# Cross-attention row maxima: negated maximum computed, transposed and loaded in two halves by key-head group

A Trainium2 kernel in raw Bass, reviewed for correctness before it was run.

## The reference

~~~python
import numpy as np
import jax
import jax.numpy as jnp
def _softmax(x, axis=-1):
    return jax.nn.softmax(x, axis=axis)
def _gelu(x):
    return jax.nn.gelu(x, approximate=True)
def _silu(x):
    return jax.nn.silu(x)
def _sigmoid(x):
    return jax.nn.sigmoid(x)
def _layernorm(x, axis=-1, eps=1e-05):
    m = jnp.mean(x, axis=axis, keepdims=True)
    v = jnp.var(x, axis=axis, keepdims=True)
    return (x - m) / jnp.sqrt(v + eps)
def _scatter_add(tgt, idx, src, axis=0):
    return tgt.at[idx].add(src)
def _segment_sum(src, seg, n):
    return jax.ops.segment_sum(src, seg, n)
kernel_name = 'mk_decoder_preln_d1_seqx_r4_fbe79a'
def setup_inputs(seed: int=0):
    np.random.seed(seed)
    _w = jnp.asarray
    def _rec_inputs():
        import jax
        import jax.numpy as jnp
        _rk = jax.random.key(seed)
        x = 7.22e-05 + 1 * jax.random.normal(jax.random.fold_in(_rk, 1), (8, 256, 512), jnp.float32)
        _lenS = 256 - jax.random.randint(jax.random.fold_in(_rk, 7), (8,), 0, max(1, 256 // 4) + 1, jnp.int32)
        _lenS2 = 256 - jax.random.randint(jax.random.fold_in(_rk, 8), (8,), 0, max(1, 256 // 4) + 1, jnp.int32)
        _ctx_512P = jax.random.normal(jax.random.fold_in(_rk, 11), (8, 16, 128), jnp.float32)
        _ctx_512c = jax.random.dirichlet(jax.random.fold_in(_rk, 511), 0.3 * jnp.ones((16,), jnp.float32), (8, 256))
        _ctx_512t = jnp.einsum('bsk,bkd->bsd', _ctx_512c, _ctx_512P)
        _ctx_512t = _ctx_512t * jax.lax.rsqrt(jnp.mean(jnp.square(_ctx_512t)) + 1e-12) * 0.953939
        ctx_512 = -0.000514642 + 1.00011 * (_ctx_512t + 0.3 * jax.random.normal(jax.random.fold_in(_rk, 611), (8, 256, 128), jnp.float32))
        return (x, ctx_512)
    x, ctx_512 = _rec_inputs()
    def _L0_attn_setup():
        import jax, jax.numpy as jnp
        import numpy as np
        DIM = 512
        HID = 1024
        H = 64
        P = HID // H
        N = 128
        G = 1
        K = 4
        Q = 128
        CONV_DIM = HID + 2 * G * N
        D_IN = 2 * HID + 2 * G * N + H
        EPS = 1e-05
        def _causal_conv_silu(xBC, w):
            kern = w.T[:, None, :]
            y = jax.lax.conv_general_dilated(xBC, kern, window_strides=(1,), padding=[(K - 1, 0)], dimension_numbers=('NHC', 'HIO', 'NHC'), feature_group_count=xBC.shape[-1])
            return y * jax.nn.sigmoid(y)
        def _ssm(x, W_in, conv_w, dt_bias, A_log, D, norm_w, W_out):
            Bsz, L, _ = x.shape
            zxbcdt = x @ W_in.T
            z = zxbcdt[..., :HID]
            xBC = zxbcdt[..., HID:HID + CONV_DIM]
            dt_raw = zxbcdt[..., HID + CONV_DIM:]
            xBC = _causal_conv_silu(xBC, conv_w)
            xs = xBC[..., :HID].reshape(Bsz, L, H, P)
            rep = H // G
            Bh = jnp.repeat(xBC[..., HID:HID + G * N].reshape(Bsz, L, G, N), rep, axis=2)
            Ch = jnp.repeat(xBC[..., HID + G * N:].reshape(Bsz, L, G, N), rep, axis=2)
            dt = jax.nn.softplus(dt_raw + dt_bias)
            A = -jnp.exp(A_log)
            nc = L // Q
            a = (dt * A).reshape(Bsz, nc, Q, H)
            cum = jnp.cumsum(a, axis=2)
            xs_c = xs.reshape(Bsz, nc, Q, H, P)
            dtc = dt.reshape(Bsz, nc, Q, H)
            Bc = Bh.reshape(Bsz, nc, Q, H, N)
            Cc = Ch.reshape(Bsz, nc, Q, H, N)
            diff = cum[:, :, :, None, :] - cum[:, :, None, :, :]
            tril = jnp.tril(jnp.ones((Q, Q), bool))[None, None, :, :, None]
            Lmat = jnp.exp(jnp.where(tril, diff, -jnp.inf))
            CB = jnp.einsum('bcihn,bcjhn->bcijh', Cc, Bc)
            M = CB * Lmat * dtc[:, :, None, :, :]
            Yd = jnp.einsum('bcijh,bcjhp->bcihp', M, xs_c)
            wdec = jnp.exp(cum[:, :, -1:, :] - cum) * dtc
            states = jnp.einsum('bcqh,bcqhn,bcqhp->bchpn', wdec, Bc, xs_c)
            chunk_decay = jnp.exp(cum[:, :, -1, :])
            def step(S, inp):
                dec, st = inp
                return (S * dec[..., None, None] + st, S)
            S0 = jnp.zeros((Bsz, H, P, N), x.dtype)
            _, Sprev = jax.lax.scan(step, S0, (chunk_decay.transpose(1, 0, 2), states.transpose(1, 0, 2, 3, 4)))
            Sprev = Sprev.transpose(1, 0, 2, 3, 4)
            Yoff = jnp.einsum('bcqh,bcqhn,bchpn->bcqhp', jnp.exp(cum), Cc, Sprev)
            y = (Yd + Yoff).reshape(Bsz, L, H, P) + D[None, None, :, None] * xs
            y = y.reshape(Bsz, L, HID)
            yz = y * (z * jax.nn.sigmoid(z))
            yn = yz * jax.lax.rsqrt(jnp.mean(yz * yz, axis=-1, keepdims=True) + EPS) * norm_w
            return yn @ W_out.T
        key = jax.random.key(seed)
        k = jax.random.split(key, 6)
        return {'x': jax.random.normal(k[0], (2, 1024, DIM), jnp.float32), 'W_in': jax.random.normal(k[1], (D_IN, DIM), jnp.float32) * DIM ** (-0.5), 'conv_w': jax.random.normal(k[2], (CONV_DIM, K), jnp.float32) * K ** (-0.5), 'dt_bias': jax.random.uniform(k[3], (H,), jnp.float32, minval=0.001, maxval=0.1), 'A_log': jnp.log(jax.random.uniform(k[4], (H,), jnp.float32, minval=1.0, maxval=16.0)), 'D': jnp.ones((H,), jnp.float32), 'norm_w': jnp.ones((HID,), jnp.float32), 'W_out': jax.random.normal(k[5], (DIM, HID), jnp.float32) * HID ** (-0.5)}
    _L0_attn_all = _L0_attn_setup()
    _L0_attn_in = {k: v for k, v in _L0_attn_all.items() if k in ('W_in', 'conv_w', 'dt_bias', 'A_log', 'D', 'norm_w', 'W_out')}
    del _L0_attn_all
    def _L0_xattn_setup():
        import jax, jax.numpy as jnp
        import numpy as np
        B, S, E = (2, 512, 512)
        QH, KVH = (32, 8)
        D = E // QH
        G = QH // KVH
        DROPOUT = 1.0
        key = jax.random.key(seed)
        k1, k2, k3 = jax.random.split(key, 3)
        q = jax.random.normal(k1, (B, S, E), dtype=jnp.float32)
        k = jax.random.normal(k2, (B, S, E // G), dtype=jnp.float32)
        v = jax.random.normal(k3, (B, S, E // G), dtype=jnp.float32)
        return {'q': q, 'k': k, 'v': v}
    _L0_xattn_all = _L0_xattn_setup()
    _L0_xattn_in = {k: v for k, v in _L0_xattn_all.items() if k in ()}
    del _L0_xattn_all
    def _L0_ffn_setup():
        import jax, jax.numpy as jnp
        import numpy as np
        TOP_K = 2
        key = jax.random.key(seed)
        ks = jax.random.split(key, 4)
        G, S, F, E, H = (4, 512, 512, 8, 512)
        return {'x': jax.random.normal(ks[0], (G, S, F), dtype=jnp.float32), 'router_logits': jax.random.normal(ks[1], (F, E), dtype=jnp.float32) * 0.02, 'gating_einsum': jax.random.normal(ks[2], (E, 2, H, F), dtype=jnp.float32) * 0.02, 'linear': jax.random.normal(ks[3], (E, H, F), dtype=jnp.float32) * 0.02, 'per_expert_scale': jnp.ones((E,), dtype=jnp.float32), 'router_scale': jnp.ones((F,), dtype=jnp.float32)}
    _L0_ffn_all = _L0_ffn_setup()
    _L0_ffn_in = {k: v for k, v in _L0_ffn_all.items() if k in ('router_logits', 'gating_einsum', 'linear', 'per_expert_scale', 'router_scale')}
    del _L0_ffn_all
    return {'x': x, 'ctx_512': ctx_512, 'L0_attn_W_in': _L0_attn_in['W_in'], 'L0_attn_conv_w': _L0_attn_in['conv_w'], 'L0_attn_dt_bias': _L0_attn_in['dt_bias'], 'L0_attn_A_log': _L0_attn_in['A_log'], 'L0_attn_D': _L0_attn_in['D'], 'L0_attn_norm_w': _L0_attn_in['norm_w'], 'L0_attn_W_out': _L0_attn_in['W_out'], 'L0_ffn_router_logits': _L0_ffn_in['router_logits'], 'L0_ffn_gating_einsum': _L0_ffn_in['gating_einsum'], 'L0_ffn_linear': _L0_ffn_in['linear'], 'L0_ffn_per_expert_scale': _L0_ffn_in['per_expert_scale'], 'L0_ffn_router_scale': _L0_ffn_in['router_scale']}
def reference(x, ctx_512, L0_attn_W_in, L0_attn_conv_w, L0_attn_dt_bias, L0_attn_A_log, L0_attn_D, L0_attn_norm_w, L0_attn_W_out, L0_ffn_router_logits, L0_ffn_gating_einsum, L0_ffn_linear, L0_ffn_per_expert_scale, L0_ffn_router_scale):
    import jax
    import jax.numpy as jnp
    def _L0_attn_ref(x, W_in, conv_w, dt_bias, A_log, D, norm_w, W_out):
        import jax, jax.numpy as jnp
        import numpy as np
        DIM = 512
        HID = 1024
        H = 64
        P = HID // H
        N = 128
        G = 1
        K = 4
        Q = 128
        CONV_DIM = HID + 2 * G * N
        D_IN = 2 * HID + 2 * G * N + H
        EPS = 1e-05
        def _causal_conv_silu(xBC, w):
            kern = w.T[:, None, :]
            y = jax.lax.conv_general_dilated(xBC, kern, window_strides=(1,), padding=[(K - 1, 0)], dimension_numbers=('NHC', 'HIO', 'NHC'), feature_group_count=xBC.shape[-1])
            return y * jax.nn.sigmoid(y)
        def _ssm(x, W_in, conv_w, dt_bias, A_log, D, norm_w, W_out):
            Bsz, L, _ = x.shape
            zxbcdt = x @ W_in.T
            z = zxbcdt[..., :HID]
            xBC = zxbcdt[..., HID:HID + CONV_DIM]
            dt_raw = zxbcdt[..., HID + CONV_DIM:]
            xBC = _causal_conv_silu(xBC, conv_w)
            xs = xBC[..., :HID].reshape(Bsz, L, H, P)
            rep = H // G
            Bh = jnp.repeat(xBC[..., HID:HID + G * N].reshape(Bsz, L, G, N), rep, axis=2)
            Ch = jnp.repeat(xBC[..., HID + G * N:].reshape(Bsz, L, G, N), rep, axis=2)
            dt = jax.nn.softplus(dt_raw + dt_bias)
            A = -jnp.exp(A_log)
            nc = L // Q
            a = (dt * A).reshape(Bsz, nc, Q, H)
            cum = jnp.cumsum(a, axis=2)
            xs_c = xs.reshape(Bsz, nc, Q, H, P)
            dtc = dt.reshape(Bsz, nc, Q, H)
            Bc = Bh.reshape(Bsz, nc, Q, H, N)
            Cc = Ch.reshape(Bsz, nc, Q, H, N)
            diff = cum[:, :, :, None, :] - cum[:, :, None, :, :]
            tril = jnp.tril(jnp.ones((Q, Q), bool))[None, None, :, :, None]
            Lmat = jnp.exp(jnp.where(tril, diff, -jnp.inf))
            CB = jnp.einsum('bcihn,bcjhn->bcijh', Cc, Bc)
            M = CB * Lmat * dtc[:, :, None, :, :]
            Yd = jnp.einsum('bcijh,bcjhp->bcihp', M, xs_c)
            wdec = jnp.exp(cum[:, :, -1:, :] - cum) * dtc
            states = jnp.einsum('bcqh,bcqhn,bcqhp->bchpn', wdec, Bc, xs_c)
            chunk_decay = jnp.exp(cum[:, :, -1, :])
            def step(S, inp):
                dec, st = inp
                return (S * dec[..., None, None] + st, S)
            S0 = jnp.zeros((Bsz, H, P, N), x.dtype)
            _, Sprev = jax.lax.scan(step, S0, (chunk_decay.transpose(1, 0, 2), states.transpose(1, 0, 2, 3, 4)))
            Sprev = Sprev.transpose(1, 0, 2, 3, 4)
            Yoff = jnp.einsum('bcqh,bcqhn,bchpn->bcqhp', jnp.exp(cum), Cc, Sprev)
            y = (Yd + Yoff).reshape(Bsz, L, H, P) + D[None, None, :, None] * xs
            y = y.reshape(Bsz, L, HID)
            yz = y * (z * jax.nn.sigmoid(z))
            yn = yz * jax.lax.rsqrt(jnp.mean(yz * yz, axis=-1, keepdims=True) + EPS) * norm_w
            return yn @ W_out.T
        return _ssm(x, W_in, conv_w, dt_bias, A_log, D, norm_w, W_out)
    def _L0_xattn_ref(q, k, v):
        import jax, jax.numpy as jnp
        import numpy as np
        B, S, E = (2, 512, 512)
        QH, KVH = (32, 8)
        D = E // QH
        G = QH // KVH
        DROPOUT = 1.0
        b, s, _ = q.shape
        qh = q.reshape(b, s, KVH, G, D).transpose(0, 2, 3, 1, 4)
        kh = k.reshape(b, s, KVH, D).transpose(0, 2, 1, 3)
        vh = v.reshape(b, s, KVH, D).transpose(0, 2, 1, 3)
        scale = 1.0 / jnp.sqrt(jnp.float32(D))
        scores = jnp.einsum('bkgsd,bktd->bkgst', qh, kh) * scale
        attn = jax.nn.softmax(scores, axis=-1) / DROPOUT
        out = jnp.einsum('bkgst,bktd->bkgsd', attn, vh)
        return out.transpose(0, 3, 1, 2, 4).reshape(b, s, E)
    def _L0_ffn_ref(x, router_logits, gating_einsum, linear, per_expert_scale, router_scale):
        import jax, jax.numpy as jnp
        import numpy as np
        TOP_K = 2
        G, S, F = x.shape
        E = router_logits.shape[-1]
        H = linear.shape[1]
        k = TOP_K
        dtype = x.dtype
        var = jnp.mean(jnp.square(x.astype(jnp.float32)), axis=-1, keepdims=True)
        router_input = x * jax.lax.rsqrt(var + 1e-06).astype(dtype)
        root_size = jax.lax.rsqrt(jnp.array(F, dtype=dtype))
        router_input = router_input * root_size * router_scale.astype(dtype)
        logits = jnp.einsum('gsd,de->gse', router_input, router_logits.astype(dtype))
        logits32 = logits.astype(jnp.float32)
        probs = jax.nn.softmax(logits32, axis=-1)
        _, choices = jax.lax.approx_max_k(logits32, k=k)
        indicator = jax.nn.one_hot(choices, E, dtype=probs.dtype).sum(axis=-2)
        renorm = jnp.sum(indicator * probs, axis=-1, keepdims=True)
        renorm = jnp.where(renorm > 0.0, renorm, 1.0)
        weights = probs / renorm
        x_flat = x.reshape((-1, F))
        batch_size = G * S
        choices_flat = choices.ravel()
        xs_order = choices_flat.argsort()
        xs_reverse_argsort = xs_order.argsort()
        xs_indices = jnp.repeat(jnp.arange(batch_size), k)[xs_order]
        sorted_xs = x_flat[xs_indices, :]
        choices_oh = jax.nn.one_hot(choices, num_classes=E, dtype=jnp.int32)
        tokens_per_expert = jnp.sum(choices_oh, axis=(0, 1, 2))
        combine_weights = (choices_oh.astype(jnp.float32) * jnp.expand_dims(weights, axis=2)).sum(axis=-1).astype(weights.dtype)
        w_gate = jnp.transpose(gating_einsum, (0, 3, 1, 2)).reshape(E, F, 2 * H)
        gate_out = jax.lax.ragged_dot(sorted_xs, w_gate.astype(dtype), group_sizes=tokens_per_expert)
        gate_out = gate_out.reshape(gate_out.shape[0], 2, H)
        activation = jax.nn.gelu(gate_out[:, 0, :]) * gate_out[:, 1, :]
        expert_outputs = jax.lax.ragged_dot(activation, linear.astype(dtype), group_sizes=tokens_per_expert)
        expert_indices = jnp.repeat(jnp.arange(E), tokens_per_expert, total_repeat_length=expert_outputs.shape[0])
        expert_outputs = expert_outputs * per_expert_scale.astype(expert_outputs.dtype)[expert_indices, None]
        out = expert_outputs[xs_reverse_argsort].reshape((G, S, k, -1))
        out = jnp.einsum('blkd,blk->bld', out, combine_weights, preferred_element_type=out.dtype)
        return out
    x = x + _L0_attn_ref(_layernorm(x, axis=-1), L0_attn_W_in, L0_attn_conv_w, L0_attn_dt_bias, L0_attn_A_log, L0_attn_D, L0_attn_norm_w, L0_attn_W_out)
    x = x + _L0_xattn_ref(_layernorm(x, axis=-1), ctx_512, ctx_512)
    x = x + _L0_ffn_ref(_layernorm(x, axis=-1), L0_ffn_router_logits, L0_ffn_gating_einsum, L0_ffn_linear, L0_ffn_per_expert_scale, L0_ffn_router_scale)
    return x
_drawn_inputs = setup_inputs
def setup_inputs(seed=0):
    import zlib
    import numpy as np
    out = dict(_drawn_inputs(seed))
    spreads = {'L0_attn_D': (1.0, 0.2),
     'L0_attn_norm_w': (1.0, 0.2),
     'L0_ffn_per_expert_scale': (1.0, 0.6),
     'L0_ffn_router_scale': (1.0, 0.6)}
    factors = {'L0_attn_dt_bias': 5.565, 'L0_ffn_router_logits': 2.932}
    for name, (base, spread) in spreads.items():
        noise = np.random.default_rng([zlib.crc32(name.encode()), seed]).standard_normal(out[name].shape)
        drawn = base * np.exp(spread * noise) if base else spread * noise
        out[name] = jnp.asarray(drawn.astype(out[name].dtype))
    for name, factor in factors.items():
        out[name] = (out[name] * factor).astype(out[name].dtype)
    return out
~~~

## The kernel before

This version passed the check below.

Parts that the change does not touch are left out, as marked.

~~~python
from contextlib import ExitStack
import concourse.bass as bass
import numpy as np
from concourse import mybir
F32 = mybir.dt.float32
BF16 = mybir.dt.bfloat16
F16 = mybir.dt.float16
I32 = mybir.dt.int32
ALU = mybir.AluOpType
ACT = mybir.ActivationFunctionType
AX = mybir.AxisListType
P = 128
NB, L, DIM = 8, 256, 512
TPB = L // P
NT = NB * TPB
KD = DIM // P
HID, NH, HP, NS = 1024, 64, 16, 128
CONV = HID + 2 * NS
NCZ, NCX = HID // P, CONV // P
TAPS = 4
HG = 4
NG = NH // HG
DROWS = 3 * (NG + HG)
QH, KVH, DH = 32, 8, 16
SLOT = 64
NE, EH = 8, 512
MT = (2 * NT * P + NE * (P - 1)) // P
WR = 4
LN_EPS, RMS_EPS, ROUTER_EPS = 1e-5, 1e-5, 1e-6
NPR = QH // 2
PARTS = 3 * DH
NHALF = NG // 2
PER_B = TPB * NG
UNITS = [(b, c, hf) for b in range(NB) for c in range(TPB) for hf in range(2)]
NS_STEPS = len(UNITS) * NHALF
PAIRS = [4, 0, 1, 2, 3]
ITEMS = [(kh, par, t, quad) for kh in range(2) for par in range(2) for t in range(TPB) for quad in range(4)]
ODD = [(quad + par) % 2 for kh, par, t, quad in ITEMS]
LEAD = 5
NORMED = [(0, 2, -44, 0), (2, 4, -43, 1), (4, 8, 4, 2), (8, 16, 37, 5)]
ROUTED = [(3, 0, 8), (5, 8, 12), (6, 12, 14), (7, 14, 16)]
ROUND = 1.5 * 2.0 ** 23 * P
def sweeps():
    left = [[(t, k) for t in range(TPB) for k in range(KVH)] for odd in range(2)]
    order = []
    for p in range(len(ITEMS)):
        odd = 1 - ODD[(p - LEAD) % len(ITEMS)]
        order.append((*left[odd].pop(0), odd))
    return order
SWEEPS = sweeps()
class Steps:
    def __init__(self, e, sem):
        self.e, self.sem, self.n = e, sem, 0
    def settle(self, instruction):
        self.n += 1
        instruction.then_inc(self.sem, 1)
        self.e.wait_ge(self.sem, self.n)
def numbered(order):
    seen, nth = {}, {}
    for piece in order:
        seen[piece[0]] = nth[piece] = seen.get(piece[0], 0) + 1
    return nth
# ... lines 63 to 144 left out
DMA_ONLY = {"freed", "mixed", "cum_out", "cum_in", "ctx_in", "n_out", "router_in", "first_expert", "r_store", "out_in", "c_weight_out", "keep_warm"}
def bank_use(stage, *key):
# ... lines 147 to 155 left out
    if stage == "product":
        group = (key[0] // len(ITEMS), key[0] % len(ITEMS) // 8)
        return ("pv", *group), ("pv_copy", *group)
    read_by = {"k_turn": "k_copy", "n_turn": "n_copy", "pv_turn": "pv_out", "r_turn": "r_copy", "r_logit": "r_keep", "c_count": "c_slots", "max": "max_fold", "xn_turn": "xn_copy", "dt": "dt_exp", "dt_turn": "dt_tok", "cb": "cb_mask", "x_turn": "xdt", "state": "state_copy",
               "expand": "expand_copy", "carry": "carried", "ones": "rstat"}
    return ((stage, *key), (read_by[stage], *key)) if stage in read_by else None
def shared_banks(order, size, use):
    at = {piece: n for n, piece in enumerate(order)}
    bank, opened_after, last = {}, {}, [None] * size
    for n, piece in enumerate(order):
        used = use(*piece)
        if used and used[0] not in bank:
            k = min(range(size), key=lambda i: -1 if last[i] is None else at[last[i]])
            if last[k] is not None:
                assert at[last[k]] < n, (piece, last[k])
                opened_after[piece] = last[k]
            bank[used[0]], last[k] = k, used[1]
    return bank, opened_after
def attention_slots():
# ... lines 175 to 177 left out
    n = len(ITEMS)
    for i in range(-n - LEAD, NB * n + 4):
        if 0 <= i < NB * n:
            put(i, ("score", i))
        if -n <= i + LEAD < (NB - 1) * n:
            put(i, ("max", (i + LEAD) // n + 1, (i + LEAD) % n))
        if 0 <= i - 1 < NB * n:
            put(i, ("exponent", i - 1))
        if -n <= i - 1 + LEAD < (NB - 1) * n:
            put(i, ("max_fold", (i - 1 + LEAD) // n + 1, (i - 1 + LEAD) % n))
        if 0 <= i - 3 < NB * n and (i - 3) % 4 == 3:
            put(i, ("product", i - 3))
    for b in range(NB):
        r = n * (b - 2)
        if b:
            put(r - 12, ("ctx_in", b))
        if b and b % 2 == 0:
            for t in range(2 * TPB):
                put(r + t, ("q_bn", b * TPB + t))
            put(r + 4, ("q_stats", b // 2))
            put(r + 5, *[("q_newton", b // 2, i) for i in range(3)])
        for t in range(TPB):
            if b:
                put(r + 2 + 2 * t, ("k_hi", b, t), ("k_lo", b, t))
                put(r + 10 + 4 * t, ("q", b, t))
                put(r + 11 + 4 * t, ("q_hi", b, t), ("q_lo", b, t), ("q_dup", b, t))
            put(r + (10 if b else 16) + 2 * t, ("k_turn", b, t))
            put(r + (10 + 1 if b else 17) + 2 * t, ("k_copy", b, t))
            put(r + 15 + 5 * t, ("q_turn", b, t, 0))
            put(r + 17 + 5 * t, ("q_copy_v", b, t, 0), ("q_turn", b, t, 1))
            put(r + 19 + 5 * t, ("q_copy_s", b, t, 1))
            put(n * (b - 1) + 6 + t, ("v_in", b, t))
        put(n * (b - 1) + n - LEAD + 1, ("nmax", b), ("n_turn", b))
        put(n * (b - 1) + n - LEAD + 2, ("n_copy", b), ("n_out", b))
        if b == 1:
            put(2, ("first_expert",))
        for g in range(4):
            at = n * b + 8 * g + 7
            put(at + 5, ("pv_copy", b, g))
            put(at + 6, ("pv_turn", b, g))
            put(at + 8, ("pv_out", b, g))
        f = n * (b + 1)
        put(f + 8, ("attend", b))
        if b == NB - 1:
            continue
        late = 7 if b == NB - 2 else 0
        put(f + 12, ("r_stats", b), ("r_newton", b))
        for t in range(TPB):
            put(f + 16 + late + 2 * t, ("r_xn", b, t), ("r_store", b, t))
            put(f + 20 + late, ("out_in", b, t))
            put(f + 17 + late + 2 * t, ("r_turn", b, t))
            put(f + 18 + late + 2 * t, ("r_copy", b, t))
# ... lines 230 to 268 left out
def layer_kernel(nc, A, out):
    x_rows = A["x"].rearrange("b s d -> (b s) d").rearrange("(t p) d -> p t d", p=P)
    ctx_rows = A["ctx_512"].rearrange("b s d -> (b s) d").rearrange("(t p) d -> p t d", p=P)
    tokens = nc.dram_tensor("normed_tokens", [(NT + 1) * P, DIM + NE], F32).ap()
    cum_dram = [nc.dram_tensor(f"cum_scratch{i}", [3, NH, TPB, P], BF16).ap() for i in range(2)]
# ... lines 274 to 276 left out
    ORDER, MIXER = whole_order()
    nth = numbered([("a_exp",)] + ORDER)
    with ExitStack() as top:
        semaphore = lambda name: top.enter_context(nc.semaphore(name))
        piece_done = {stage: semaphore(stage) for stage in sorted({piece[0] for piece in nth} - DMA_ONLY)}
        def done(*piece):
            return piece_done[piece[0]], nth[piece]
        tensor_step, vector_step, scalar_step, gpsimd_step = (semaphore(f"{n}_step") for n in ("tensor", "vector", "scalar", "gpsimd"))
        load_ident, load_const, load_r, load_m = (semaphore(f"load_{n}") for n in ("ident", "const", "router", "moe"))
        load_x = [semaphore(f"load_x{i}") for i in range(3)]
        load_w = {kind: semaphore(f"load_w_{kind}") for kind in ("dt", "xbc", "z", "out")}
        store_cum, load_ctx, load_max = (semaphore(n) for n in ("store_cum", "load_ctx", "load_max"))
        load_cum = [semaphore(f"load_cum{c}") for c in range(TPB)]
        store_tokens = [semaphore(f"store_tokens{i}") for i in range(2)]
        store_weights = semaphore("store_weights")
        load_e = [semaphore(f"load_e{i}") for i in range(WR)]
        def sb(stack, name, shape, dt=F32):
            return stack.enter_context(nc.sbuf_tensor(name, shape, dt))
        def bank(stack, name):
            return stack.enter_context(nc.psum_tensor(name, [P, 512], F32))
        x_sb = sb(top, "x_sb", [P, NT, DIM])
        ident = sb(top, "ident", [P, P])
        ident16 = sb(top, "ident16", [P, P], F16)
        xn = sb(top, "xn", [P, DIM])
        a_xn = [sb(top, "a_xn0", [P, DIM]), xn]
# ... lines 302 to 305 left out
        xbc = [sb(top, "xbc0", [P, NCX, L])]
        as_heads = lambda a: a.rearrange("p c t -> p (c t)").bitcast(F16).rearrange("p (h s) -> p h s", s=SLOT)
        as_ctx = lambda a: a.rearrange("p (t k d) -> p t k d", t=TPB, k=KVH)
        q_st = [as_heads(xnT[0][:, :, :]), as_heads(xbc[0][:, 0:4, :])]
        k_st = [as_heads(xbc[0][:, 4 + 2 * t:6 + 2 * t, :]).rearrange("p (k two) s -> p k two s", two=2) for t in range(TPB)]
        ctx = [as_ctx(xbc[0][:, 8 + i, :]) for i in range(2)]
        with ExitStack() as st:
# ... lines 313 to 341 left out
            LT = sb(st, "LT", [P, TPB, NG // 2, P], BF16)
            RT = sb(st, "RT", [P, TPB, HG * P], BF16)
# ... lines 344 to 354 left out
        work = lambda *use: work_ps[work_bank[use]]
        work16 = lambda *use: work(*use)[:, :].bitcast(F16)
        score_ps = decay_ps
        heads_of = lambda hf: slice(hf * NH // 2, (hf + 1) * NH // 2)
        mixed = lambda s: ("mix_v" if s % 2 else "mix_g", s)
        logit = sb(top, "logit", [P, NT, NE])
# ... lines 361 to 368 left out
        out_init = semaphore("out_init")
        with ExitStack() as st:
            w_e = sb(st, "w_e", [P, WR, KD, 2 * EH + DIM])
        with ExitStack() as st:
# ... lines 373 to 379 left out
            counts = sb(st, "counts", [P, 4, NE])
            slot_of = sb(st, "slot_of", [P, 2, NT])
            rounded = sb(st, "rounded", [P, 2, NT])
            tile_of = sb(st, "tile_of", [P, 2, NT])
            place_of = sb(st, "place_of", [P, 2, NT])
            neg_mean = sb(st, "neg_mean", [P, TPB])
            last_rows = sb(st, "last_rows", [P, 3, 2, TPB])
            places = [[sb(st, f"place{c}_{t}", [P, P], F16) for t in range(NT)] for c in range(2)]
            own_tile = [sb(st, f"own_tile{i}", [P, NT, MT], F16) for i in range(2)]
            unfilled = sb(st, "unfilled", [P, MT])
            ids = sb(st, "ids", [P, MT], mybir.dt.uint32)
            row_w = sb(st, "row_w", [P, MT])
            picked_w = sb(st, "picked_w", [P, 2, NE])
        with ExitStack() as st:
            sb(st, "room_for_first_expert", [P, 1, KD, 2 * EH + DIM])
            v_aug = [sb(st, f"v_aug{i}", [P, TPB, KVH, 32]) for i in range(2)]
            maxes = [sb(st, f"maxes{i}", [P, TPB, QH]) for i in range(2)]
            nmax = [sb(st, f"nmax{i}", [P, TPB, QH], F16) for i in range(2)]
            nmaxT = [sb(st, f"nmaxT{i}", [QH, L], F16) for i in range(2)]
            ctx.append(sb(st, "ctx2", [P, TPB, KVH, DH]))
            qT = [sb(st, f"qT{i}", [P, NPR, L], F16) for i in range(2)]
            kT = [sb(st, f"kT{i}", [P, KVH, L], F16) for i in range(2)]
            qT.append(sb(st, "qT2", [P, NPR, L], F16))
            kT.append(sb(st, "kT2", [P, KVH, L], F16))
            prob = [sb(st, f"prob{i}", [P, 512]) for i in range(12)]
            pv = [sb(st, f"pv{i}", [P, 512]) for i in range(2)]
            recip = [sb(st, f"recip{i}", [P, 4, 4]) for i in range(2)]
            o_tok = [sb(st, f"o_tok{i}", [P, TPB, DIM]) for i in range(2)]
            r_xnT = [sb(st, f"r_xnT{i}", [P, KD, P]) for i in range(2)]
            r_bn = sb(st, "r_bn", [P, TPB, 6])
            r_mv = sb(st, "r_mv", [P, NT, 2])
            r_rows = sb(st, "r_rows", [P, 4, NT])
            w_router = sb(st, "w_router", [P, KD, NE])
            s_router = sb(st, "s_router", [P, KD])
            lower = sb(st, "lower", [P, NE, NE])
            e_scale = sb(st, "e_scale", [P, NE])
            mean_sq = sb(st, "mean_sq", [P, 4, NT])
# ... lines 417 to 420 left out
        N_ITEMS = len(ITEMS)
        with ExitStack() as st:
# ... lines 423 to 437 left out
            scatter = semaphore("scatter")
            gather = [semaphore(f"gather{i}") for i in range(3)]
            owners_known, placed, ids_known, row_known = (
                semaphore(n) for n in ("owners_known", "placed", "ids_known", "row_known"))
            x_turned, turn_copied, gated, gelu_done, upped, act_done, act_turned, downed, y_done = (
                semaphore(n) for n in ("x_turned", "turn_copied", "gated", "gelu_done", "upped", "act_done", "act_turned", "downed", "y_done"))
        turn_of_x = lambda i: 2 * i - 1 if i else 0
        turn_of_act = lambda i: 2 * i + 2 if i < MT - 1 else 2 * MT - 1
        PLACED = [(c, t) for c in range(2) for t in range(NT)]
        def root_guess(e, own, v, y, tmp):
            own.settle(e.tensor_scalar(tmp.bitcast(I32), v.bitcast(I32), 1, None, ALU.arith_shift_right))
            return e.tensor_scalar(y.bitcast(I32), tmp.bitcast(I32), -1.0, float(0x5F3759DF), ALU.mult, ALU.add)
        def newton_step(e, own, v, y, tmp):
# ... lines 451 to 460 left out
        def variance_guess(e, own, mv, rows, ts):
            own.settle(e.tensor_scalar(rows[:, 0, ts], mv[:, ts, 1], LN_EPS, None, ALU.add))
            return root_guess(e, own, rows[:, 0, ts], rows[:, 1, ts], rows[:, 2, ts])
        def channels(e, ps, at, b, col, width):
# ... lines 465 to 467 left out
        def turned(e, ps, source, n=4):
            for k in range(n):
                m = e.transpose(ps[:, k * P:(k + 1) * P], source(k), (ident16 if ps.dtype == F16 else ident)[:, :])
            return m
        def tensor_mixer(e, piece):
# ... lines 473 to 497 left out
            elif stage == "cb":
                b, c = key
                bc, tok, ps = xbc[b % 2], slice(c * P, (c + 1) * P), work(*piece)
                e.wait_ge(*done("x_gate", b, 4))
                if c == 0:
# ... lines 503 to 659 left out
        def vector_mixer(e, own, piece):
# ... lines 661 to 666 left out
            elif stage == "stats":
# ... lines 668 to 671 left out
                own.settle(m)
                variance_guess(e, own, mv, rows, slice(first, end)).then_inc(piece_done[stage], 1)
            elif stage == "xn":
                b, t = key
# ... lines 676 to 680 left out
            elif stage == "constants":
# ... lines 682 to 692 left out
                e.wait_ge(*done("a_exp"))
                e.tensor_scalar(head_w[:, 3:4], head_w[:, 2:3], -1.0, None, ALU.mult).then_inc(piece_done[stage], 1)
                e.wait_ge(*done(stage))
            elif stage == "log1p":
# ... lines 697 to 826 left out
        def gpsimd_mixer(e, own, piece):
# ... lines 828 to 852 left out
            elif stage == "dx":
                b, c, hf = key
                u, cts = UNITS.index(tuple(key)), slice(4 * hf, 4 * hf + 4)
                e.wait_ge(*done("x_gate", b, 2 * hf + 1))
                if u:
# ... lines 858 to 909 left out
        def tensor_attention(e, piece):
            stage, *key = piece
            if stage == "keep_warm":
                e.wait_ge(*done("exponent", NB * N_ITEMS - 1))
                repeated(e, key[1])
            if stage == "mixed":
                e.wait_ge(*done("x_add", NT - 1))
            elif stage == "k_turn":
                b, t = key
                e.wait_ge(*done("k_lo", b, t))
                m = turned(e, work16(*piece), lambda k: k_st[t][:, k, :, :].rearrange("p a s -> p (a s)"), KVH)
                m.then_inc(piece_done[stage], 1)
            elif stage == "q_turn":
                b, t, half = key
                e.wait_ge(*done("q_lo", b, t))
                e.wait_ge(*done("q_dup", b, t))
                pair = lambda k: 2 * (half * NPR // 2 + k)
                m = turned(e, work16(*piece), lambda k: q_st[t][:, pair(k):pair(k) + 2, :].rearrange("p a s -> p (a s)"), NPR // 2)
                m.then_inc(piece_done[stage], 1)
            elif stage == "max":
                b, p = key
                t, k, odd = SWEEPS[p]
                base = SLOT * odd
                if p == 0:
                    e.wait_ge(*done("k_copy", b, 1))
                    e.wait_ge(*done("q_copy_v", b, 1, 0))
                    e.wait_ge(*done("q_copy_s", b, 1, 1))
                for hh in range(2):
                    m = e.matmul(work(*piece)[:, hh * L:(hh + 1) * L], qT[b % 3][base:base + PARTS, 2 * k + hh, t * P:(t + 1) * P], kT[b % 3][base:base + PARTS, k, :], start=True, stop=True)
                m.then_inc(piece_done[stage], 1)
            elif stage == "n_turn":
                b, = key
                e.wait_ge(*done("nmax", b))
                for t in range(TPB):
                    m = e.transpose(work16(*piece)[0:QH, t * P:(t + 1) * P], nmax[b % 2][:, t, :], ident16[:, :])
                m.then_inc(piece_done[stage], 1)
            elif stage == "score":
                s, = key
                b, (kh, par, t, quad) = s // N_ITEMS, ITEMS[s % N_ITEMS]
                base, k = SLOT * ODD[s % N_ITEMS], 4 * kh + quad
                if s % N_ITEMS == 0:
                    e.wait_ge(load_max, 32 * (b + 1))
                e.wait_ge(*(done("exponent", s - 3) if s >= 3 else done("bound", NS_STEPS - 1)))
                e.matmul(score_ps[s % 3][:, :], kT[b % 3][base:base + PARTS + 1, k, t * P:(t + 1) * P],
                         qT[b % 3][base:base + PARTS + 1, 2 * k:2 * k + 2, :], start=True, stop=True).then_inc(piece_done[stage], 1)
            elif stage == "product":
                s, = key
                b, (kh, par, t, quad) = s // N_ITEMS, ITEMS[s % N_ITEMS]
                if s % N_ITEMS == 3:
                    e.wait_ge(*done("v_in", b, 1))
                e.wait_ge(*done("exponent", s))
                for q in range(4):
                    m = e.matmul(work("pv", b, s % N_ITEMS // 8)[32 * q:32 * q + 32, :], v_aug[b % 2][:, t, 4 * kh + q, :], prob[(s - 3 + q) % 12][:, :],
                                 start=(t == 0), stop=(t == TPB - 1), tile_position=(0, 32 * q))
                m.then_inc(piece_done[stage], 1)
            elif stage == "pv_turn":
                b, g = key
                e.wait_ge(*done("pv_copy", b, g))
                turned(e, work(*piece), lambda i: pv[g % 2][:, i * P:(i + 1) * P]).then_inc(piece_done[stage], 1)
            elif stage == "r_turn":
# ... lines 970 to 989 left out
        def scalar_attention(e, piece):
# ... lines 991 to 998 left out
            elif stage == "k_hi":
                b, t = key
                both = ctx[b % 3][:, t, :, :].rearrange("p k (o d) -> p k o d", o=1).to_broadcast([P, KVH, 2, DH])
                e.wait_ge(load_ctx, 16 * (b + 1))
                if b:
# ... lines 1004 to 1021 left out
            elif stage == "q_copy_s":
                b, t, half = key
                e.wait_ge(*done("q_turn", b, t, half))
                if b >= 3 and t == 0:
                    e.wait_ge(*done("score", N_ITEMS * (b - 2) - 1))
                e.activation(qT[b % 3][:, NPR // 2:NPR, t * P:(t + 1) * P], work16("q_turn", b, t, half).rearrange("p (k j) -> p k j", j=P), ACT.Copy).then_inc(piece_done[stage], 1)
            elif stage == "exponent":
                s, = key
# ... lines 1030 to 1069 left out
        def vector_attention(e, own, piece):
# ... lines 1071 to 1094 left out
            elif stage == "r_init":
# ... lines 1096 to 1100 left out
                e.tensor_copy(earlier[:, :], before[:, :])
                e.tensor_scalar(id_base[:, :], token_off[:, 0:1], float(NT * P), None, ALU.add)
                for k in range(KD):
                    m = e.tensor_scalar(w_router[:, k, :], w_router[:, k, :], s_router[:, k:k + 1], None, ALU.mult)
                m.then_inc(piece_done[stage], 1)
            elif stage == "q_bn":
# ... lines 1107 to 1110 left out
            elif stage == "q_stats":
                j, = key
                ts = slice(2 * TPB * j, 2 * TPB * (j + 1))
                e.wait_ge(*done("q_bn", ts.stop - 1))
                for t in range(2 * TPB):
                    m = e.bn_aggr(a_mv[:, ts.start + t, :], a_bn[:, t, :])
                own.settle(m)
                variance_guess(e, own, a_mv, a_rows, ts).then_inc(piece_done[stage], 1)
            elif stage == "k_copy":
                b, t = key
                e.wait_ge(*done("k_turn", b, t))
                if b >= 3 and t == 0:
                    e.wait_ge(*done("score", N_ITEMS * (b - 2) - 1))
                e.tensor_copy(kT[b % 3][:, :, t * P:(t + 1) * P], work16("k_turn", b, t).rearrange("p (k j) -> p k j", j=P)).then_inc(piece_done[stage], 1)
            elif stage == "q_copy_v":
                b, t, half = key
                e.wait_ge(*done("q_turn", b, t, half))
                e.tensor_copy(qT[b % 3][:, 0:NPR // 2, t * P:(t + 1) * P], work16("q_turn", b, t, half).rearrange("p (k j) -> p k j", j=P)).then_inc(piece_done[stage], 1)
            elif stage == "max_fold":
                b, p = key
                t, k, odd = SWEEPS[p]
                first = NPR * odd + 2 * k
                e.wait_ge(*done("max", b, p))
                e.reduce_max(maxes[b % 2][:, t, first:first + 2], work("max", b, p)[:, :].rearrange("p (h t) -> p h t", h=2), AX.X).then_inc(piece_done[stage], 1)
            elif stage == "nmax":
                b, = key
                e.wait_ge(*done("max_fold", b, N_ITEMS - 1))
                if b >= 2:
                    e.wait_ge(*done("n_turn", b - 2))
                e.tensor_scalar(nmax[b % 2][:, :, :], maxes[b % 2][:, :, :], -1.0, None, ALU.mult).then_inc(piece_done[stage], 1)
            elif stage == "n_copy":
                b, = key
                e.wait_ge(*done("n_turn", b))
                if b >= 2:
                    e.wait_ge(load_max, 32 * (b - 1))
                e.tensor_copy(nmaxT[b % 2][:, :], work16("n_turn", b)[0:QH, 0:L]).then_inc(piece_done[stage], 1)
            elif stage == "pv_out":
                b, g = key
                kh, par = g // 2, g % 2
                ps = work("pv_turn", b, g)
                e.wait_ge(*done("pv_turn", b, g))
                own.settle(e.reciprocal(recip[g % 2][:, :, :], ps[:, :].rearrange("p (b q w) -> p b q w", b=4, q=4)[:, :, :, DH]))
                if b >= 2 and g == 0:
                    e.wait_ge(*done("attend", b - 2))
                for t in range(TPB):
                    cols = o_tok[b % 2][:, t, :].rearrange("p (kh q2 qp hh odd d) -> p kh qp odd hh q2 d", kh=2, q2=2, qp=2, hh=2, odd=2)
                    outs = ps[:, :].rearrange("p (hh t q2 qp w) -> p t qp hh q2 w", hh=2, t=TPB, q2=2, qp=2)[:, t, :, :, :, 0:DH]
                    over = recip[g % 2][:, :, :].rearrange("p (hh t) (q2 qp o) -> p t qp hh q2 o", hh=2, q2=2, o=1)[:, t, :, :, :, :]
                    for qp in range(2):
                        m = e.tensor_tensor(cols[:, kh, qp, (qp + par) % 2, :, :, :], outs[:, qp, :, :, :], over[:, qp, :, :, :].to_broadcast([P, 2, 2, DH]), ALU.mult)
                m.then_inc(piece_done[stage], 1)
            elif stage == "attend_v":
                b, = key
                e.wait_ge(*done("pv_out", b, 3))
                e.tensor_tensor(x_sb[:, b * TPB, :], x_sb[:, b * TPB, :], o_tok[b % 2][:, 0, :], ALU.add).then_inc(piece_done[stage], 1)
            elif stage == "r_stats":
# ... lines 1167 to 1173 left out
                own.settle(m)
                variance_guess(e, own, r_mv, r_rows, slice(b * TPB, (b + 1) * TPB)).then_inc(piece_done[stage], 1)
            elif stage == "last_stats":
                t, = key
# ... lines 1178 to 1180 left out
                own.settle(e.bn_aggr(r_mv[:, tile, :], r_bn[:, t, :]))
                e.tensor_scalar(neg_mean[:, t:t + 1], r_mv[:, tile, 0:1], -1.0, None, ALU.mult).then_inc(piece_done[stage], 1)
            elif stage == "last_newton":
                ts = slice((NB - 1) * TPB, NT)
                e.tensor_scalar(last_rows[:, 0, 0, :], r_mv[:, ts, 1], LN_EPS, None, ALU.add)
                own.settle(e.tensor_scalar(last_rows[:, 0, 1, :], r_mv[:, ts, 1], 1.0 + ROUTER_EPS, LN_EPS * ROUTER_EPS, ALU.mult, ALU.add))
                rows = [last_rows[:, i, :, :].rearrange("p a t -> p (a t)") for i in range(3)]
# ... lines 1188 to 1193 left out
            elif stage == "c_scale":
                g, = key
                last, first, end = ROUTED[g]
                ts = slice(first, end)
                e.wait_ge(*done("r_newton", last))
                own.settle(e.tensor_tensor(mean_sq[:, 0, ts], r_rows[:, 1, ts], r_rows[:, 1, ts], ALU.mult))
                own.settle(e.tensor_tensor(mean_sq[:, 0, ts], mean_sq[:, 0, ts], r_mv[:, ts, 1], ALU.mult))
                own.settle(e.tensor_scalar(mean_sq[:, 0, ts], mean_sq[:, 0, ts], ROUTER_EPS, None, ALU.add))
                root_guess(e, own, mean_sq[:, 0, ts], mean_sq[:, 1, ts], mean_sq[:, 2, ts]).then_inc(piece_done[stage], 1)
            elif stage == "c_logit":
                g, = key
                last, first, end = ROUTED[g]
                ts = slice(first, end)
                over_e = lambda a: a.rearrange("p (t o) -> p t o", o=1).to_broadcast([P, end - first, NE])
                if last < NB - 1:
# ... lines 1209 to 1211 left out
                scale = mean_sq[:, 1, ts] if last < NB - 1 else last_rows[:, 1, 1, :]
                own.settle(e.tensor_scalar(mean_sq[:, 1, ts], scale, float(np.float32(DIM) ** np.float32(-0.5)), None, ALU.mult))
                own.settle(e.tensor_tensor(logit[:, ts, :], logit[:, ts, :], over_e(mean_sq[:, 1, ts]), ALU.mult))
                own.settle(e.reduce_max(mean_sq[:, 3, ts], logit[:, ts, :], AX.X))
                e.tensor_tensor(weight[:, ts, :], logit[:, ts, :], over_e(mean_sq[:, 3, ts]), ALU.subtract).then_inc(piece_done[stage], 1)
            elif stage == "c_rank":
                g, = key
                last, first, end = ROUTED[g]
                ts, n = slice(first, end), end - first
                e.wait_ge(*done("r_keep", last, 1))
                la = logit[:, ts, :].rearrange("p t (e o) -> p t e o", o=1).to_broadcast([P, n, NE, NE])
# ... lines 1223 to 1228 left out
                own.settle(e.reduce_sum(rank[:, 0:n, :], larger[:, 0:n, :, :], AX.X))
                e.tensor_scalar(sel[2][:, ts, :], rank[:, 0:n, :], 2.0, None, ALU.is_lt).then_inc(piece_done[stage], 1)
                e.tensor_scalar(sel[0][:, ts, :], rank[:, 0:n, :], 0.0, None, ALU.is_equal)
                own.settle(e.tensor_scalar(sel[1][:, ts, :], rank[:, 0:n, :], 1.0, None, ALU.is_equal))
            elif stage == "c_weight":
                g, = key
                last, first, end = ROUTED[g]
                ts, n = slice(first, end), end - first
                over_e = lambda a: a.rearrange("p (t o) -> p t o", o=1).to_broadcast([P, n, NE])
                e.wait_ge(*done("c_exp", g))
# ... lines 1239 to 1244 left out
            elif stage == "c_slots":
                g, = key
                _, first, end = ROUTED[g]
                ts, n = slice(first, end), end - first
                width, ps = n * NE, work("c_count", g)
                e.wait_ge(*done("c_count", g))
# ... lines 1251 to 1281 left out
        def shift_row(e, own, mv, rows, ts):
            own.settle(e.tensor_tensor(rows[:, 3, ts], mv[:, ts, 0], rows[:, 1, ts], ALU.mult))
            return e.tensor_scalar(rows[:, 3, ts], rows[:, 3, ts], -1.0, None, ALU.mult)
        def gpsimd_attention(e, own, piece):
            stage, *key = piece
# ... lines 1287 to 1290 left out
            elif stage == "q_newton":
                j, step = key
                ts = slice(2 * TPB * j, 2 * TPB * (j + 1))
                e.wait_ge(*(done("q_newton", j, step - 1) if step else done("q_stats", j)))
                m = newton_step(e, own, a_rows[:, 0, ts], a_rows[:, 1, ts], a_rows[:, 2, ts])
# ... lines 1296 to 1299 left out
            elif stage == "k_lo":
                b, t = key
                both = ctx[b % 3][:, t, :, :].rearrange("p k (o d) -> p k o d", o=1).to_broadcast([P, KVH, 2, DH])
                e.wait_ge(*done("k_hi", b, t))
                e.tensor_tensor(k_st[t][:, :, :, DH:2 * DH], both, k_st[t][:, :, :, 0:DH], ALU.subtract).then_inc(piece_done[stage], 1)
# ... lines 1305 to 1308 left out
            elif stage == "v_in":
# ... lines 1310 to 1312 left out
                if b >= 2 and t == 0:
                    e.wait_ge(*done("product", N_ITEMS * (b - 1) - 1))
                e.tensor_copy(v_aug[b % 2][:, t, :, 0:DH], ctx[b % 3][:, t, :, :]).then_inc(piece_done[stage], 1)
            elif stage == "q_dup":
# ... lines 1317 to 1325 left out
            elif stage == "r_newton":
                b, = key
                e.wait_ge(*done("r_stats", b))
                row_newton(e, own, r_mv, r_rows, slice(b * TPB, (b + 1) * TPB)).then_inc(piece_done[stage], 1)
            elif stage == "place":
                c, t = key
# ... lines 1332 to 1339 left out
        def sync_attention(e, piece):
# ... lines 1341 to 1346 left out
                e.dma_start(w_router[:, :, :], A["L0_ffn_router_logits"].rearrange("(k p) e -> p k e", p=P)).then_inc(load_r, 16)
                e.dma_start(s_router[:, :], A["c_router_scale"]).then_inc(load_r, 16)
                e.dma_start(lower[:, :, :], A["c_lower"].rearrange("p (a b) -> p a b", a=NE)).then_inc(load_r, 16)
                e.dma_start(e_scale[:, :], A["L0_ffn_per_expert_scale"].rearrange("(o e) -> o e", o=1).to_broadcast([P, NE])).then_inc(load_r, 16)
            elif stage == "ctx_in":
                b, = key
                if b >= 3:
                    e.wait_ge(*done("v_in", b - 3, 1))
                    e.wait_ge(*done("k_lo", b - 3, 1))
                e.dma_start(ctx[b % 3][:, :, :, :].rearrange("p t k d -> p t (k d)"), ctx_rows[:, b * TPB:(b + 1) * TPB, :]).then_inc(load_ctx, 16)
                e.wait_ge(load_ctx, 16 * (b + 1))
            elif stage == "first_expert":
                e.dma_start(row_id[:, :], A["c_row_id"]).then_inc(load_m, 16)
                e.dma_start(before[:, :], A["c_before"]).then_inc(load_m, 16)
                e.dma_start(token_off[:, :], A["c_token_off"]).then_inc(load_m, 16)
                e.dma_start(tile_id[:, :], A["c_tile_id"]).then_inc(load_m, 16)
                e.dma_start(w_e[:, 0, :, :], expert_dram[:, 0, :, :]).then_inc(load_e[0], 16)
            elif stage == "n_out":
                b, = key
                e.wait_ge(*done("n_copy", b))
                for odd in range(2):
                    row = SLOT * odd + PARTS
                    e.dma_start(qT[b % 3][row:row + 1, :, :], nmaxT[b % 2][odd * NPR:(odd + 1) * NPR, :]).then_inc(load_max, 16)
                e.wait_ge(load_max, 32 * (b + 1))
            elif stage == "out_in":
                b, t = key
                tile = b * TPB + t
                e.wait_ge(*done("attend", b))
                if b == NB - 1:
                    e.wait_ge(*done("attend_v", b))
                e.dma_start(out[tile * P:(tile + 1) * P, :], x_sb[:, tile, :]).then_inc(out_init, 16)
                if tile == NT - 1:
                    e.dma_start(out[NT * P:(NT + 1) * P, :], x_sb[:, 0, :]).then_inc(out_init, 16)
            elif stage == "r_store":
                b, t = key
                tile = b * TPB + t
                e.wait_ge(*done("r_xn", b, t))
                e.dma_start(tokens[tile * P:(tile + 1) * P, 0:DIM], r_xn[t][:, :]).then_inc(store_tokens[t], 16)
                if tile == NT - 1:
                    e.dma_start(tokens[NT * P:(NT + 1) * P, 0:DIM], r_xn[t][:, :]).then_inc(store_tokens[t], 16)
            elif stage == "c_weight_out":
                g, = key
# ... lines 1389 to 1458 left out
        def vector_experts(e, own):
# ... lines 1460 to 1467 left out
            step(e.reduce_sum(owner_f[:, 2, :], owned[:, :, 0:NE], AX.X))
            step(e.tensor_scalar(owner_f[:, 0, :], owner_f[:, 2, :], 1.0, None, ALU.subtract))
            step(e.tensor_scalar(owner_f[:, 1, :], owner_f[:, 0, :], float(WR), float(-WR), ALU.is_ge, ALU.mult))
            step(e.tensor_tensor(owner_f[:, 1, :], owner_f[:, 1, :], owner_f[:, 0, :], ALU.add))
# ... lines 1472 to 1478 left out
            def weigh(i):
                e.wait_ge(downed, i + 1)
                e.wait_ge(row_known, i + 1)
                if i >= 3:
                    e.wait_ge(scatter, 16 * (i - 2))
                e.tensor_scalar(y_out[i % 3][:, :], down_ps[i % 2][:, :], row_w[:, i:i + 1], None, ALU.mult).then_inc(y_done, 1)
            for i in range(MT):
                row_weight(i)
# ... lines 1487 to 1494 left out
        def gpsimd_experts(e):
# ... lines 1496 to 1505 left out
            def put_back(i):
                e.wait_ge(y_done, i + 1)
                e.wait_ge(*((scatter, 16 * i) if i else (out_init, 16 * (NT + 1))))
                e.indirect_dma_start(out=out, out_offset=bass.IndirectOffsetOnAxis(ap=ids[:, i:i + 1], axis=0),
                                     in_=y_out[i % 3][:, :], in_offset=None, compute_op=ALU.add).then_inc(scatter, 16)
            fetch(0)
            fetch(1)
# ... lines 1513 to 1606 left out
def kernel(**inputs):
# ... lines 1608 to 1624 left out
    for name, value in arrays.items():
        feeds[name + "_dram"] = value
        aps[name] = nc.dram_tensor(name + "_dram", value.shape, mybir.dt.from_np(value.dtype), kind="ExternalInput").ap()
    out = nc.dram_tensor("out_dram", ((NT + 1) * P, DIM), F32, kind="ExternalOutput").ap()
# ... lines 1629 to 1632 left out
~~~

## The change

The row maxima that the scores of batch b subtract were finished, negated, transposed and sent to the extra rows of `qT` in one piece, just before the first score of that batch. The change reorders the max sweeps so that key heads 0 to 3 are complete after the first 16 sweeps. It then runs `nmax`, `n_turn`, `n_copy` and `n_out` once per half. The first half of the scores waits only for the first load and the second half for the second, so the chain of vector, tensor and DMA work leaves the critical point between batches.

~~~diff
--- before.py
+++ after.py
@@ -36,13 +36,14 @@
 PAIRS = [4, 0, 1, 2, 3]
 ITEMS = [(kh, par, t, quad) for kh in range(2) for par in range(2) for t in range(TPB) for quad in range(4)]
 ODD = [(quad + par) % 2 for kh, par, t, quad in ITEMS]
 LEAD = 5
+HALF = QH // 2
 NORMED = [(0, 2, -44, 0), (2, 4, -43, 1), (4, 8, 4, 2), (8, 16, 37, 5)]
 ROUTED = [(3, 0, 8), (5, 8, 12), (6, 12, 14), (7, 14, 16)]
 ROUND = 1.5 * 2.0 ** 23 * P
 def sweeps():
-    left = [[(t, k) for t in range(TPB) for k in range(KVH)] for odd in range(2)]
+    left = [[(t, k) for k in range(KVH) for t in range(TPB)] for odd in range(2)]
     order = []
     for p in range(len(ITEMS)):
         odd = 1 - ODD[(p - LEAD) % len(ITEMS)]
         order.append((*left[odd].pop(0), odd))
@@ -206,10 +207,12 @@
             put(r + 15 + 5 * t, ("q_turn", b, t, 0))
             put(r + 17 + 5 * t, ("q_copy_v", b, t, 0), ("q_turn", b, t, 1))
             put(r + 19 + 5 * t, ("q_copy_s", b, t, 1))
             put(n * (b - 1) + 6 + t, ("v_in", b, t))
-        put(n * (b - 1) + n - LEAD + 1, ("nmax", b), ("n_turn", b))
-        put(n * (b - 1) + n - LEAD + 2, ("n_copy", b), ("n_out", b))
+        for h in range(2):
+            put(n * (b - 1) + n // 2 * (h + 1) - LEAD + 1, ("nmax", b, h))
+            put(n * (b - 1) + n // 2 * (h + 1) - LEAD + 2, ("n_turn", b, h))
+            put(n * (b - 1) + n // 2 * (h + 1) - LEAD + 3, ("n_copy", b, h), ("n_out", b, h))
         if b == 1:
             put(2, ("first_expert",))
         for g in range(4):
             at = n * b + 8 * g + 7
@@ -394,9 +397,9 @@
             sb(st, "room_for_first_expert", [P, 1, KD, 2 * EH + DIM])
             v_aug = [sb(st, f"v_aug{i}", [P, TPB, KVH, 32]) for i in range(2)]
             maxes = [sb(st, f"maxes{i}", [P, TPB, QH]) for i in range(2)]
             nmax = [sb(st, f"nmax{i}", [P, TPB, QH], F16) for i in range(2)]
-            nmaxT = [sb(st, f"nmaxT{i}", [QH, L], F16) for i in range(2)]
+            nmaxT = [[sb(st, f"nmaxT{i}_{h}", [HALF, L], F16) for h in range(2)] for i in range(2)]
             ctx.append(sb(st, "ctx2", [P, TPB, KVH, DH]))
             qT = [sb(st, f"qT{i}", [P, NPR, L], F16) for i in range(2)]
             kT = [sb(st, f"kT{i}", [P, KVH, L], F16) for i in range(2)]
             qT.append(sb(st, "qT2", [P, NPR, L], F16))
@@ -937,19 +940,19 @@
                 for hh in range(2):
                     m = e.matmul(work(*piece)[:, hh * L:(hh + 1) * L], qT[b % 3][base:base + PARTS, 2 * k + hh, t * P:(t + 1) * P], kT[b % 3][base:base + PARTS, k, :], start=True, stop=True)
                 m.then_inc(piece_done[stage], 1)
             elif stage == "n_turn":
-                b, = key
-                e.wait_ge(*done("nmax", b))
+                b, h = key
+                e.wait_ge(*done("nmax", b, h))
                 for t in range(TPB):
-                    m = e.transpose(work16(*piece)[0:QH, t * P:(t + 1) * P], nmax[b % 2][:, t, :], ident16[:, :])
+                    m = e.transpose(work16(*piece)[0:HALF, t * P:(t + 1) * P], nmax[b % 2][:, t, h * HALF:(h + 1) * HALF], ident16[:, :])
                 m.then_inc(piece_done[stage], 1)
             elif stage == "score":
                 s, = key
                 b, (kh, par, t, quad) = s // N_ITEMS, ITEMS[s % N_ITEMS]
                 base, k = SLOT * ODD[s % N_ITEMS], 4 * kh + quad
-                if s % N_ITEMS == 0:
-                    e.wait_ge(load_max, 32 * (b + 1))
+                if s % (N_ITEMS // 2) == 0:
+                    e.wait_ge(load_max, 32 * (2 * b + kh + 1))
                 e.wait_ge(*(done("exponent", s - 3) if s >= 3 else done("bound", NS_STEPS - 1)))
                 e.matmul(score_ps[s % 3][:, :], kT[b % 3][base:base + PARTS + 1, k, t * P:(t + 1) * P],
                          qT[b % 3][base:base + PARTS + 1, 2 * k:2 * k + 2, :], start=True, stop=True).then_inc(piece_done[stage], 1)
             elif stage == "product":
@@ -1128,23 +1131,24 @@
                 e.tensor_copy(qT[b % 3][:, 0:NPR // 2, t * P:(t + 1) * P], work16("q_turn", b, t, half).rearrange("p (k j) -> p k j", j=P)).then_inc(piece_done[stage], 1)
             elif stage == "max_fold":
                 b, p = key
                 t, k, odd = SWEEPS[p]
-                first = NPR * odd + 2 * k
+                first = HALF * (k // 4) + HALF // 2 * odd + 2 * (k % 4)
                 e.wait_ge(*done("max", b, p))
                 e.reduce_max(maxes[b % 2][:, t, first:first + 2], work("max", b, p)[:, :].rearrange("p (h t) -> p h t", h=2), AX.X).then_inc(piece_done[stage], 1)
             elif stage == "nmax":
-                b, = key
-                e.wait_ge(*done("max_fold", b, N_ITEMS - 1))
+                b, h = key
+                cs = slice(h * HALF, (h + 1) * HALF)
+                e.wait_ge(*done("max_fold", b, N_ITEMS // 2 * (h + 1) - 1))
                 if b >= 2:
-                    e.wait_ge(*done("n_turn", b - 2))
-                e.tensor_scalar(nmax[b % 2][:, :, :], maxes[b % 2][:, :, :], -1.0, None, ALU.mult).then_inc(piece_done[stage], 1)
+                    e.wait_ge(*done("n_turn", b - 2, h))
+                e.tensor_scalar(nmax[b % 2][:, :, cs], maxes[b % 2][:, :, cs], -1.0, None, ALU.mult).then_inc(piece_done[stage], 1)
             elif stage == "n_copy":
-                b, = key
-                e.wait_ge(*done("n_turn", b))
+                b, h = key
+                e.wait_ge(*done("n_turn", b, h))
                 if b >= 2:
-                    e.wait_ge(load_max, 32 * (b - 1))
-                e.tensor_copy(nmaxT[b % 2][:, :], work16("n_turn", b)[0:QH, 0:L]).then_inc(piece_done[stage], 1)
+                    e.wait_ge(load_max, 32 * (2 * (b - 2) + h + 1))
+                e.tensor_copy(nmaxT[b % 2][h][:, :], work16("n_turn", b, h)[0:HALF, 0:L]).then_inc(piece_done[stage], 1)
             elif stage == "pv_out":
                 b, g = key
                 kh, par = g // 2, g % 2
                 ps = work("pv_turn", b, g)
@@ -1361,14 +1365,15 @@
                 e.dma_start(token_off[:, :], A["c_token_off"]).then_inc(load_m, 16)
                 e.dma_start(tile_id[:, :], A["c_tile_id"]).then_inc(load_m, 16)
                 e.dma_start(w_e[:, 0, :, :], expert_dram[:, 0, :, :]).then_inc(load_e[0], 16)
             elif stage == "n_out":
-                b, = key
-                e.wait_ge(*done("n_copy", b))
+                b, h = key
+                e.wait_ge(*done("n_copy", b, h))
                 for odd in range(2):
                     row = SLOT * odd + PARTS
-                    e.dma_start(qT[b % 3][row:row + 1, :, :], nmaxT[b % 2][odd * NPR:(odd + 1) * NPR, :]).then_inc(load_max, 16)
-                e.wait_ge(load_max, 32 * (b + 1))
+                    e.dma_start(qT[b % 3][row:row + 1, h * NPR // 2:(h + 1) * NPR // 2, :],
+                                nmaxT[b % 2][h][odd * NPR // 2:(odd + 1) * NPR // 2, :]).then_inc(load_max, 16)
+                e.wait_ge(load_max, 32 * (2 * b + h + 1))
             elif stage == "out_in":
                 b, t = key
                 tile = b * TPB + t
                 e.wait_ge(*done("attend", b))
~~~

## The check

The check is the build for the chip, then a run in the instruction-level simulator with its race detector on. The run must end, and the outputs must be finite and agree with the reference within bounds. The ways it can end:

A. it passes
B. a data race: two accesses to the same memory (SBUF, PSUM or DRAM) that nothing orders, a PSUM bank conflict among them
C. a semaphore race: a wait that different increments can meet, or an increment or clear that is not ordered with a wait and can change what the wait sees
D. deadlock or hang: instructions wait on each other for ever, whether the build finds the cycle, the simulator stops, or the run times out
E. NaN or inf turns up in an output or on the way
F. wrong values: finite, but they differ from the reference by more than the check allows
G. a read of memory that was never written or still holds another tile's data, or an access out of bounds
H. the build refuses the kernel: no space, an operand or instruction that the hardware rules do not allow, or a check of the builder such as low-precision accumulation
I. the chip stops the program with an error

## The review, before the run

**Sweep order (if wrong, stale maxima).** `nmax(b, 0)` waits for `max_fold(b, 15)`, so the first 16 sweeps must cover k = 0..3 for both parities.
- For p = 0..15, `ODD[(p - LEAD) % 32]` reads indices 27..31 and 0..10: 0,1,0,1,0,0,1,0,1,0,1,0,1,1,0,1. That is eight of each.
- Each `left[odd]` list is now k-major with two t per k. Eight pops give exactly k = 0..3, t = 0..1.
- The second half takes the remaining eight of each. Safe.

**Layout.** The column is `HALF * (k // 4) + HALF // 2 * odd + 2 * (k % 4)` plus hh.
- Half h owns columns 16h..16h+15. After the transpose, row 8·odd + 2(k%4) + hh sits in `nmaxT[b % 2][h]`.
- `n_out` sends rows 8·odd..8·odd+7 to heads 8h..8h+7, which gives head 2k + hh in row 48 or 112. That is what `score` reads through `2 * k:2 * k + 2`.
- The transpose output is 16 × 128 per t. `n_copy` reads `[0:HALF, 0:L]`, all of it written. Both sides start at partition 0.

**`load_max`.** Each `n_out` adds 2 × 16, and sync then waits for 32(2b+h+1), so no two pieces are in flight together.
- Scores wait at items 0 and 16 for 32(2b+kh+1); kh is 0 and 1 there.
- `n_copy` waits for 32(2(b−2)+h+1), which is the load that last read the same `nmaxT`. Counts agree.

**Reuse of `qT[b % 3]`.** `n_out(b, 0)` now runs while `max(b, 16..31)` is still reading.
- The sweeps read partitions base..base+47 and heads 8..15. The DMA writes partitions 48 and 112, heads 0..7. Disjoint.
- `n_out(b, 1)` may overlap the first scores of b, which read heads 0..7 while it writes 8..15. Disjoint.
- The copies that write all 128 partitions precede `max(b, 0)` through its waits on `q_copy_v` and `q_copy_s`.
- Scores of batch b−3 precede those copies through the `N_ITEMS * (b - 2) - 1` waits.

**`maxes` and `nmax`.** `maxes` is written and read on the vector engine, with a semaphore wait before the read. `nmax` is reused only after `n_turn(b - 2, h)`, the reader of the same columns.

**Order and deadlock.**
- `max_fold(b, 15)` is at slot 32(b−1)+11, `nmax` at +12, `n_turn` at +13, `n_copy` and `n_out` at +14.
- The second half's `n_out` is at 32b−2, before score 32b.
- Every new wait names an earlier piece, so no cycle appears.

**PSUM banks.** `bank_use` passes the longer key through to `("n_copy", b, h)`.
- When `n_turn` opens at slot 13, the live banks are one max, one `pv_turn` and one `k_turn`, so it is the fourth.
- At slot 14, after `n_turn`, the count again reaches four at the `max` open and at the `product` open.
- Three of the eight banks are `score_ps`, so up to five remain for work. The size of `work_ps` is not shown.
- At slot −19 the mixer's pieces also hold banks, but attention needs three, the same as around the `q_turn` slots that already built. The assertion in `shared_banks` would stop the build otherwise.

**SBUF, the place that deserves least trust.** `nmaxT` was two tiles of 512 bytes per partition and is now four. SBUF reserves those bytes on all partitions, so every later attention tile moves up by 1024 bytes.
- The tiles in use before the mixer ends (`v_aug` to `kT1`) ended 56064 bytes into that stack and now end at 57088. They alias mixer tiles whose order is not shown.
- The tail of the stack also moves, towards whatever room was reserved for `counts`, `places` and their neighbours.
- If either boundary was exact, an unordered overlap appears.
- Total space looks adequate: roughly 56 KB of lasting tiles, about 113 KB here and some 15 KB more, against about 208 KB.

**Numerics.** The same maxima are rounded to the same fp16. Nothing changes.

Chances: A 71%, B 12%, C 2%, D 2%, E 1%, F 4%, G 2%, H 6%, I 0%.

Forecast: A.

## The result

The version passed the check. It also gave the right result on a Trainium2 chip.

## Which parts matter

Each of these was run through the same check:

- the change without its part at lines 941 to 951 (from `b, = key`) of the kernel before: was refused by the build ("ValueError: too many values to unpack (expected 1) /   line 1634, in kernel: layer_kernel(nc, aps, out) /   line 1536, in layer_kernel: @block.tensor")
- the change without its part at lines 1136 to 1370 (from `b, = key`) of the kernel before: was refused by the build ("ValueError: too many values to unpack (expected 1) /   line 1632, in kernel: layer_kernel(nc, aps, out) /   line 1545, in layer_kernel: @block.vector")

## Why

The chain for one half runs `max` → `max_fold` → `nmax` → `n_turn` → `n_copy` → `n_out` → `score`. Each link has a wait keyed by (b, p) up to `max_fold`, then by (b, h) or by a count.

**First half complete.** `nmax(b, 0)` waits for `done("max_fold", b, N_ITEMS // 2 * (h + 1) - 1)`, sweep 15. `ODD` repeats with period 16, so any 16 consecutive sweeps hold eight of each parity. With `for k in range(KVH) for t in range(TPB)`, eight pops give k = 0..3 for both t. With the old t-major list they would give t = 0 and k = 0..7. Half 0 would then negate columns not yet filled for t = 1 (not run).

**Layout.** `first = HALF * (k // 4) + HALF // 2 * odd + 2 * (k % 4)` puts each half in 16 adjacent columns. After the transpose, rows 8·odd to 8·odd+7 go to heads 8h to 8h+7 of row 48 or 112. The old `NPR * odd + 2 * k` would have grouped columns by parity, so half 0 would have carried only parity 0 (not run).

**`load_max`.** Each `n_out` adds 32, and sync then waits for `32 * (2 * b + h + 1)` before the next piece. The DMA page of the Trainium skill warns that a count shared by DMAs in flight together can be filled by the later one. The sync wait keeps the two halves apart. Items 0 and 16 of each batch wait for 32(2b+1) and 32(2b+2). With the old wait `32 * (b + 1)`, the first score of batch 1 would have asked for 64, both halves of batch 0, and nothing shown would order it after its own load (not run).

**`qT` while still being read.** `n_out(b, 0)` is now placed among the slots of sweeps 16 to 31 of batch b. They read `qT[b % 3][base:base + PARTS, ...]`, partitions 0..47 or 64..111, and only heads 8..15. The DMA writes partitions 48 and 112, heads 0..7. The first 16 scores do read row 48 or 112, but only heads 0..7, while `n_out(b, 1)` writes heads 8..15. The query copies write all partitions. They come first because `max(b, 0)` waits for `q_copy_v(b, 1, 0)` and `q_copy_s(b, 1, 1)`.

**Reuse of `nmax` and `nmaxT`.** `nmax` waits for `done("n_turn", b - 2, h)`, and `n_copy` for `32 * (2 * (b - 2) + h + 1)`. Both name the same half two batches earlier.

**Banks and build order.** `bank_use` returns `(read_by[stage], *key)`, so the longer key needs no edit. The assertion in `shared_banks` held, since the build passed.

**What the runs show.** Both runs with a part left out failed at the build with "too many values to unpack (expected 1)". They show that the tensor and vector stages must take the new (b, h) keys; the sync stage was left out in the second run too, but the message names the vector block. They say nothing of waits or layout, which the passing check and the code support.

**Not settled.** `nmaxT` grows from 1024 to 2048 bytes per partition, moving later tiles of that stack up by 1024 bytes. For batch 0, `nmax` and `nmaxT` are also used earlier: slots −20 and −18 instead of −4 and −3. No race was reported, but the mixer tiles at those addresses and the margin left are not in the printed lines. Nothing shown gives the time saved.

## On a chip

The version also gave the right result on a Trainium2 chip, which leaves open other DMA timings, other inputs and the points listed above as not settled. The DMA page of the Trainium skill says that only the full count shows that all data has landed, and every printed wait on `load_max` asks for the full sum of all pieces up to and including the one it needs, while sync issues no later piece before that sum is reached.

## The review in hindsight

The forecast was right. Two steps decided it. The count of sweeps 0 to 15 found eight of each parity and so a complete half. The partition argument, "The DMA writes partitions 48 and 112, heads 0..7. Disjoint.", closed the new overlap between `n_out(b, 0)` and the later sweeps.

The `load_max` sums were worked out for the writer, the scores and the reuse of `nmaxT`, which is where a half-updated change would most likely have slipped.

One real gap: under SBUF the review counted the 1024-byte shift but did not say that `nmax` and `nmaxT` are first used about fifteen slots earlier for batch 0. Comparing the old `put(n * (b - 1) + n - LEAD + 1, ...)` with the new `n // 2 * (h + 1)` at b = 0 shows it. That is a second reason to ask which mixer tiles share those addresses. Its counts of live banks could not be closed from the printed lines either, as it said itself; the build closed them.

## What to carry to other kernels

When one hand-over is split into halves, recount every wait on its semaphore from the new number of increments, and keep the two halves on one semaphore from being confused, for instance by waiting for the full sum before issuing the next half. Check that the producer's order really finishes the first half before the first hand-over, and that the early write is disjoint from reads still running, by partition or by column. A run that fails only because keys no longer match shows that the edited places belong together, and nothing about their waits.
